# A change to a kernel

A Trainium2 kernel in raw Bass. Each change is traced through the code before it is run; then its result is given, and at the end why.

## The inputs

From the reference program:

~~~python
kernel_name = 'mk_macaron_d2_jaxref_r8_13ceb9'
~~~

The reference program's inputs, by name, type and shape:

~~~text
L0_attn_x: float32 [8, 256, 128]
L0_attn_w_qkv: float32 [384, 128]
L0_attn_b_qkv: float32 [384]
L0_attn_w_lepe: float32 [128, 1, 3]
L0_attn_b_lepe: float32 [128]
L0_ffn_router_w: float32 [64, 128]
L0_ffn_w_gate: float32 [64, 128, 96]
L0_ffn_w_up: float32 [64, 128, 96]
L0_ffn_w_down: float32 [64, 96, 128]
L0_ffn_ws_gate_up: float32 [128, 192]
L0_ffn_ws_down: float32 [96, 128]
L1_attn_Wq: float32 [128, 1024]
L1_attn_bq: float32 [1024]
L1_attn_Wk: float32 [128, 1024]
L1_attn_Wv: float32 [128, 1024]
L1_attn_Wproj: float32 [1024, 128]
L1_attn_bproj: float32 [128]
L1_attn_Wr: float32 [128, 160]
L1_attn_br: float32 [160]
L1_attn_b_nd: float32 [10, 128]
L1_ffn_Wg: float32 [128, 8]
L1_ffn_bg: float32 [8]
L1_ffn_W1: float32 [8, 128, 512]
L1_ffn_b1: float32 [8, 512]
L1_ffn_W2: float32 [8, 512, 128]
L1_ffn_b2: float32 [8, 128]
~~~

## The kernel

This version passes the check below. Parts that the changes do not touch are left out, as marked.

~~~python
from contextlib import ExitStack
import numpy as np
import concourse.bass as bass
from concourse import mybir
F32 = mybir.dt.float32
BF16 = mybir.dt.bfloat16
I32 = mybir.dt.int32
F32R = mybir.dt.float32r
ALU = mybir.AluOpType
ACT = mybir.ActivationFunctionType
AX = mybir.AxisListType
ds = bass.ds
P = 128
BATCH = 8
SEQ = 256
TOKENS = BATCH * SEQ
TILES = TOKENS // P
BLOCK = 512
EPS = 1e-5
E0, TOP0, F0, CAPACITY = 64, 8, 96, 64
E1, F1 = 8, 512
FC1 = F1 // P
class Chain:
    def __init__(self, sem, start=0):
        self.sem, self.n = sem, start
    def on(self, ins):
        self.n += 1
        ins.then_inc(self.sem, 1)
        return self.n
class Core:
    def __init__(self, nc, ctx):
        self.nc, self.ctx = nc, ctx
        self.stage_sems = []
        self.indirect_sems = [ctx.enter_context(nc.semaphore(f"indirect{i}")) for i in range(8)]
        self.indirect_counts = [0] * 8
    def sem(self, name):
        s = self.ctx.enter_context(self.nc.semaphore(name))
        self.stage_sems.append(s)
        return s
    def indirect(self, totals):
        own = [(self.indirect_sems[i], self.indirect_counts[i]) for i in range(len(totals))]
        for i, n in enumerate(totals):
            self.indirect_counts[i] += n
        return own
def wait_sent(eng, sent, n):
    sem, before = sent
    eng.wait_ge(sem, before + n)
def bcast(ap, n):
    return ap.unsqueeze(len(ap.shape)).to_broadcast(list(ap.shape) + [n])
def constants(core):
    nc, ctx = core.nc, core.ctx
    core.x = ctx.enter_context(nc.sbuf_tensor("x", [P, TILES, P], F32))
    core.ident = ctx.enter_context(nc.sbuf_tensor("ident", [P, P], F32))
    core.identb = ctx.enter_context(nc.sbuf_tensor("identb", [P, P], BF16))
    core.tri = ctx.enter_context(nc.sbuf_tensor("tri", [P, P], BF16))
    core.ones = ctx.enter_context(nc.sbuf_tensor("ones", [P, P], BF16))
    core.psum = ctx.enter_context(nc.psum_tensor("psum", [P, 8, 512], F32))
    core.bank = [core.psum[:, i, :] for i in range(8)]
    core.const_filled = core.sem("const_filled")
    core.const_ready = core.sem("const_ready")
    def pool(eng):
        eng.memset(core.ident[:, :], 0.0).then_inc(core.const_filled, 1)
        eng.memset(core.identb[:, :], 0.0).then_inc(core.const_filled, 1)
        eng.memset(core.tri[:, :], 1.0).then_inc(core.const_filled, 1)
        eng.memset(core.ones[:, :], 1.0).then_inc(core.const_ready, 1)
        eng.wait_ge(core.const_filled, 3)
        for m in (core.ident, core.identb):
            eng.affine_select(out=m[:, :], in_=m[:, :], compare_op=ALU.not_equal, fill=1.0,
                              base=0, pattern=[[-1, P]], channel_multiplier=1).then_inc(core.const_ready, 1)
        eng.affine_select(out=core.tri[:, :], in_=core.tri[:, :], compare_op=ALU.is_ge, fill=0.0,
                          base=0, pattern=[[1, P]], channel_multiplier=-1).then_inc(core.const_ready, 1)
    return pool
class LayerNorm:
    def __init__(self, core, ctx, name, xn=None):
        nc = core.nc
        self.core = core
        sb = lambda n, s, d=F32: ctx.enter_context(nc.sbuf_tensor(f"{name}_{n}", s, d))
        self.xn = sb("xn", [P, TILES, P]) if xn is None else xn
        self.xnT = sb("xnT", [P, TOKENS])
# ... lines 80 to 92 left out
    def vector(self, dve):
        c = Chain(self.chain)
        def step(ins):
            dve.wait_ge(c.sem, c.on(ins))
# ... lines 97 to 107 left out
        step(dve.tensor_tensor(t, rstd, rstd, ALU.mult))
        step(dve.tensor_tensor(t, t, ve, ALU.mult))
        step(dve.tensor_scalar(t, t, -0.5, 1.5, ALU.mult, ALU.add))
        step(dve.tensor_tensor(rstd, rstd, t, ALU.mult))
        for t in range(TILES):
            dve.tensor_scalar(self.xn[:, t, :], x[:, t, :], self.mean_var[:, t, 0:1], self.rstd[:, t:t + 1],
                              ALU.subtract, ALU.mult).then_inc(self.xn_ready, 1)
    def tensor(self, pe):
        for t in range(TILES):
            pe.wait_ge(self.xn_ready, t + 1)
            last = pe.transpose(self.ps[t // 4][:, P * (t % 4):P * (t % 4) + P], self.xn[:, t, :],
                                self.core.ident[:, :])
            if t % 4 == 3:
                last.then_inc(self.turned, 1)
    def scalar(self, act):
        act.wait_ge(self.var_ready, 1)
        act.activation(self.std[:, :], self.ve[:, :], ACT.Sqrt).then_inc(self.std_ready, 1)
        for q in range(4):
            act.wait_ge(self.turned, q + 1)
            act.activation(self.xnT[:, 512 * q:512 * q + 512], self.ps[q][:, :], ACT.Copy).then_inc(self.xnT_ready, 1)
# ... lines 128 to 133 left out
    pe.matmul(out, lhs[1], rhs[0], start=start, stop=False)
    pe.matmul(out, lhs[0], rhs[1], start=False, stop=False)
    return pe.matmul(out, lhs[0], rhs[0], start=False, stop=stop)
def mixture_one(core, name, ctx, w):
    nc = core.nc
# ... lines 139 to 151 stand in the diff
    rows = sb("rows", [P, K, TILES, ROW])
    ln = LayerNorm(core, ctx, name, xn=rows[:, 0, :, 0:P])
    empty = sb("empty", [P, ROW])
    wg = sb("wg", [P, E1])
    bg = sb("bg", [P, E1])
    logit = sb("logit", [P, TILES, 2 * E1])
    top = sb("top", [P, TILES, 8])
    repl = sb("repl", [P, TILES, 2 * E1])
    taken = sb("taken", [P, TILES, E1])
    sel = sb("sel", [P, TILES, E1], BF16)
# ... lines 162 to 177 stand in the diff
    lowp = sb("lowp", [P, TILES])
    slot = sb("slot", [P, K, TILES], I32)
    most = sb("most", [P, TILES])
    ex = sb("ex", [P, TILES, E1])
    total = sb("total", [P, TILES])
# ... lines 183 to 196 stand in the diff
    ps_logit = bank[7].rearrange("p (a n) -> p a n", a=4)
    ps_rank = bank[4][:, 0:P]
    ps_count = bank[5][:, 0:E1]
    sem = lambda n: core.sem(f"{name}_{n}")
    loaded = sem("loaded")
# ... lines 202 to 204 left out
    lower_ready = sem("lower_ready")
# ... lines 206 to 210 left out
    sel_ready = sem("sel_ready")
    chosen_ready = sem("chosen_ready")
    ranked = sem("ranked")
    counted = sem("counted")
    experts_ready = sem("experts_ready")
# ... lines 216 to 223 stand in the diff
    h_done = sem("h_done")
    relu_done = sem("relu_done")
    y_done = sem("y_done")
    y_ready = sem("y_ready")
    back_loaded = [sem(f"back_loaded{i}") for i in range(4)]
    def sync(sp):
        sp.dma_start(wg[:, :], w["Wg"]).then_inc(loaded, 16)
        sp.dma_start(bg[:, :], w["bg"].unsqueeze(0).to_broadcast([P, E1])).then_inc(loaded, 16)
        sp.wait_ge(empty_filled, 2)
# ... lines 233 to 259 stand in the diff
    def gpsimd(pool):
        pool.memset(empty[:, 0:P], 0.0).then_inc(empty_filled, 1)
        pool.iota(empty[:, P:ROW].bitcast(I32), [[0, ROW - P]], base=NOWHERE, channel_multiplier=0).then_inc(empty_filled, 1)
        pool.iota(rows[:, :, :, P:P + 1].rearrange("p k t n -> p k (t n)").bitcast(I32), [[1, K], [K, TILES]], base=0,
                  channel_multiplier=K * TILES).then_inc(numbered, 1)
# ... lines 265 to 273 stand in the diff
                           base=0, pattern=[[1, E1], [-1, E1]], channel_multiplier=0).then_inc(lower_ready, 1)
        pool.wait_ge(emptied, 16)
        pool.wait_ge(numbered, 2)
        pool.wait_ge(rows_doubled, 1)
        pool.wait_ge(slots_ready, 2)
        for k in range(K):
            for t in range(TILES):
                pool.indirect_dma_start(slots_dram[:, :], bass.IndirectOffsetOnAxis(ap=slot[:, k, t:t + 1], axis=0),
                                        rows[:, k, t, :], None, bounds_check=PASSES * SLOTS - 1,
# ... lines 283 to 293 stand in the diff
        for q in range(4):
            pe.wait_ge(ln.xnT_ready, q + 1)
            for i in range(4 * q, 4 * q + 4):
                last = pe.matmul(ps_logit[:, i // 4, E1 * (i % 4):E1 * (i % 4) + E1], ln.xnT[:, P * i:P * i + P],
                                 wg[:, :], start=True, stop=True)
# ... lines 299 to 304 stand in the diff
                             stop=(d == TILES - 1), skip_group_check=True)
# ... lines 306 to 334 stand in the diff
            if i + 1 < PASSES:
                turn(i + 1)
            hidden(i)
            if i >= 1:
                down(i - 1)
        down(PASSES - 1)
    def scalar(act):
        ln.scalar(act)
        act.wait_ge(ln.xn_ready, TILES)
# ... lines 344 to 357 stand in the diff
        def step(ins):
            dve.wait_ge(c_.sem, c_.on(ins))
        def over_tiles(ap):
            return ap.unsqueeze(1).to_broadcast([P, TILES, E1])
        dve.wait_ge(logits_done, 1)
        dve.wait_ge(absent_filled, 1)
        step(dve.tensor_tensor(logit[:, :, 0:E1].rearrange("p (a b) e -> p a b e", b=4),
                               ps_logit[:, :, 0:4 * E1].rearrange("p a (b e) -> p a b e", b=4),
                               bg[:, :].unsqueeze(1).unsqueeze(1).to_broadcast([P, 4, 4, E1]), ALU.add))
# ... lines 367 to 370 left out
        step(dve.memset(top[:, :, K:8], ABSENT))
        for t in range(TILES):
            last = dve.match_replace(repl[:, t, :], top[:, t, :], logit[:, t, :], TAKEN)
        step(last)
        dve.tensor_scalar(sel[:, :, :], repl[:, :, 0:E1], 1.0e38, None, ALU.is_gt).then_inc(sel_ready, 1)
        step(dve.tensor_scalar(taken[:, :, :], repl[:, :, 0:E1], 1.0e38, None, ALU.is_gt))
        step(dve.tensor_reduce(chosen_f[:, :], taken[:, :, :].rearrange("p t e -> p e t"), AX.X, ALU.add))
# ... lines 378 to 387 stand in the diff
        step(dve.tensor_scalar(offset[:, :], first_tile[:, :], float(SLOTS), None, ALU.mult))
        dve.wait_ge(ranked, 1)
        step(dve.tensor_tensor(place[:, :, :], ps_rank.rearrange("p (t e) -> p t e", e=E1), over_tiles(offset[:, :]),
                               ALU.add))
        step(dve.tensor_tensor(place[:, :, :], place[:, :, :], taken[:, :, :], ALU.mult))
        dve.tensor_reduce(both[:, :], place[:, :, :], AX.X, ALU.add)
        step(dve.tensor_reduce(high[:, :], place[:, :, :], AX.X, ALU.max))
        dve.tensor_scalar(slot[:, 1, :], high[:, :], -1.0, None, ALU.add).then_inc(slots_ready, 1)
        step(dve.tensor_tensor(lowp[:, :], both[:, :], high[:, :], ALU.subtract))
# ... lines 397 to 405 stand in the diff
        step(dve.tensor_reduce(den[:, :], ex[:, :, :], AX.X, ALU.add))
# ... lines 407 to 436 stand in the diff
                for t in range(4 * q, 4 * q + 4):
                    last = dve.scalar_tensor_tensor(core.x[:, t, :], back[:, t, k, :], weight[:, k, t:t + 1],
                                                    core.x[:, t, :], ALU.mult, ALU.add)
                step(last)
    return dict(sync=sync, gpsimd=gpsimd, tensor=tensor, scalar=scalar, vector=vector)
def mixture_zero(core, name, ctx, w):
    nc = core.nc
    sb = lambda n, s, d=F32: ctx.enter_context(nc.sbuf_tensor(f"{name}_{n}", s, d))
    ln = LayerNorm(core, ctx, name)
    bank = core.bank
# ... lines 447 to 449 left out
    WSLOTS = 10
    QUADS = E0 // WE
    CE = BLOCK // CAPACITY
# ... lines 453 to 461 left out
    ex = sb("ex", [P, TILES, E0])
# ... lines 463 to 465 left out
    base = sb("base", [P, TILES, E0])
# ... lines 467 to 471 left out
    count = sb("count", [1, 1], I32)
    zeros = sb("zeros", [P, BLOCK], BF16)
# ... lines 474 to 477 left out
    S = sb("S", [P, RING, BLOCK], BF16)
# ... lines 479 to 481 left out
    act_s = sb("act_s", [F0, 2, BLOCK])
    hT = sb("hT", [F0, 2, BLOCK])
# ... lines 484 to 489 left out
    ST = sb("ST", [P, RING, BLOCK])
    summed = sb("summed", [P, P])
    sem = lambda n: core.sem(f"{name}_{n}")
# ... lines 493 to 501 left out
    weights_ready = sem("weights_ready")
# ... lines 503 to 514 left out
    w_loaded = [sem(f"w_loaded{i}") for i in range(WSLOTS)]
# ... lines 516 to 520 left out
    y_done = sem("y_done")
# ... lines 522 to 540 left out
    def sync(sp):
# ... lines 542 to 544 left out
        sp.dma_start(number[:, :], w["slot_number"].unsqueeze(0).to_broadcast([P, CAPACITY])).then_inc(loaded, 16)
        for q in range(QUADS):
            s = q % WSLOTS
            if q >= WSLOTS:
                sp.wait_ge(y_done, q - WSLOTS + 1)
            sp.dma_start(wgu[s][:, :, :], w["gate_up"][:, WE * q:WE * q + WE, :]).then_inc(w_loaded[s], 16)
            sp.dma_start(wd[s][:, :, :], w["down"][:, WE * q:WE * q + WE, :]).then_inc(w_loaded[s], 16)
    def gpsimd(pool):
        pool.memset(zeros[:, :], 0.0).then_inc(filled, 1)
        pool.memset(place[:, TILES, :], 0.0).then_inc(filled, 1)
        for i, (value, rest, parts) in enumerate(three_parts):
            for k, (full, out) in enumerate(((value, rest), (rest, parts[2]))):
                pool.wait_ge(rounded, 2 * i + (k + 1))
                pool.tensor_tensor(out, full, parts[k], ALU.subtract).then_inc(cut, 1)
# ... lines 559 to 562 left out
    def tensor(pe):
# ... lines 564 to 571 left out
        def shared(q):
            gate, up = bank[2 * (q % 2)], bank[2 * (q % 2) + 1]
            xq = ln.xnT[:, BLOCK * q:BLOCK * q + BLOCK]
            if q >= 2:
                pe.wait_ge(sh_added, q - 1)
            pe.matmul(gate[0:F0, :], wsgu[:, 0:F0], xq, start=True, stop=True)
            pe.matmul(up[0:F0, :], wsgu[:, F0:2 * F0], xq, start=True, stop=True).then_inc(sh_gu, 1)
        def shared_out(q):
            pe.wait_ge(sh_h, q + 1)
            for t in range(4):
                last = pe.matmul(bank[2 * (q % 2)][:, P * t:P * t + P], hT[:, q % 2, P * t:P * t + P], wsd[:, :],
# ... lines 583 to 590 left out
        for h in range(2):
            m = mask[:, 8 * h:8 * h + 8, :].rearrange("p t e -> p (t e)")
            pe.matmul(bank[4 + h], core.tri[:, :], m, start=True, stop=True)
            last = pe.matmul(bank[6 + h], core.ones[:, :], m, start=True, stop=True)
# ... lines 595 to 602 left out
        n = pe.value_load(count[0:1, 0:1], min_val=1, max_val=TILES)
# ... lines 604 to 606 left out
        for half in range(2):
# ... lines 608 to 612 left out
            with pe.Fori(0, n) as t:
                for k in range(HALF):
                    pe.wait_ge(s_made[half], t * HALF + (k + 1))
                    for i in range(3):
                        pe.matmul(bank[k], xpart[:, i, ds(t, 1), :].rearrange("p t n -> p (t n)"), S[:, k, :],
                                  start=False, stop=False, skip_group_check=True)
                    for j in range(WP):
                        p = (half * HALF + k) * WP + j
                        rhs = wpart[:, ds(t, 1), 2 * p:2 * p + 2, :].rearrange("p t e i -> p (t e i)")
# ... lines 622 to 628 left out
        def gate_up(q):
            s = q % WSLOTS
            pe.wait_ge(w_loaded[s], 32 * (q // WSLOTS + 1))
# ... lines 632 to 639 left out
        def turn_hidden(q):
# ... lines 641 to 643 left out
            for j in range(2):
                last = pe.transpose(turned_bank(q)[:, P * j:P * j + P], hidden[:, q % 2, j, :], core.ident[:, :])
            last.then_inc(h_turned, 1)
        def down(q):
# ... lines 648 to 657 left out
            last.then_inc(y_done, 1)
# ... lines 659 to 696 left out
    def scalar(act):
        def copy(out, in_):
            return act.activation(out, in_, ACT.Copy)
# ... lines 700 to 703 left out
        act.activation(ex[:, :, :], ex[:, :, :], ACT.Exp).then_inc(exp_done, 1)
# ... lines 705 to 709 left out
        for q in range(4):
# ... lines 711 to 714 left out
            if q == 1:
                round_part(0, 1)
                act.wait_ge(weights_ready, 1)
# ... lines 718 to 721 left out
        n = act.value_load(count[0:1, 0:1], min_val=1, max_val=TILES)
        for k in range(2 * HALF):
            act.wait_ge(gathered, k + 1)
            act.activation(XT[:, BLOCK * k:BLOCK * k + BLOCK], bank[k % HALF], ACT.Copy).then_inc(xt_ready, 1)
# ... lines 726 to 738 left out
        with act.Fori(0, n) as t:
            for k in range(CHUNKS):
                act.wait_ge(c_turned, t * CHUNKS + (k + RING + 1))
                act.wait_ge(combined, t * CHUNKS + (k + 1))
                copy(ST[:, k % RING, :].bitcast(F32R), bank[k % RING].bitcast(BF16)[:, 0:BLOCK]).then_inc(st_ready, 1)
    def vector(dve):
        ln.vector(dve)
        c = Chain(chain)
        def step(ins):
            dve.wait_ge(c.sem, c.on(ins))
        def shared_hidden(q):
# ... lines 750 to 752 left out
            dve.tensor_tensor(hT[:, q % 2, :], act_s[:, q % 2, :], bank[2 * (q % 2) + 1][0:F0, :],
                              ALU.mult).then_inc(sh_h, 1)
        def shared_add(q):
            dve.wait_ge(sh_y, q + 1)
            xq = core.x[:, 4 * q:4 * q + 4, :]
            dve.scalar_tensor_tensor(xq, bank[2 * (q % 2)].rearrange("p (t n) -> p t n", n=P), 0.5, xq,
                                     ALU.mult, ALU.add).then_inc(sh_added, 1)
        most, den = (col[:, i, :] for i in range(2))
        dve.wait_ge(logits_done, 1)
        for h in range(2):
            lg = bank[4 + h].rearrange("p (t e) -> p t e", e=E0)
            step(dve.tensor_reduce(most[:, 8 * h:8 * h + 8], lg, AX.X, ALU.max))
            step(dve.tensor_tensor(ex[:, 8 * h:8 * h + 8, :], lg, bcast(most[:, 8 * h:8 * h + 8], E0), ALU.subtract))
        dve.sem_inc(shifted, 1)
        dve.wait_ge(exp_done, 1)
        for i in range(TILES):
            last = dve.max(top[:, i, :], ex[:, i, :])
        step(last)
        shared_hidden(0)
        for i in range(TILES):
            last = dve.match_replace(repl[:, i, :], top[:, i, :], ex[:, i, :], -1.0)
# ... lines 774 to 778 left out
        step(dve.scalar_tensor_tensor(weight[:, :, :], repl[:, :, :], 0.0, ex[:, :, :], ALU.is_lt, ALU.mult))
        step(dve.tensor_reduce(den, top[:, :, :], AX.X, ALU.add))
        step(dve.reciprocal(den, den))
        step(dve.tensor_scalar(den, den, 0.5, None, ALU.mult))
        step(dve.tensor_tensor(weight[:, :, :], weight[:, :, :], bcast(den, E0), ALU.mult))
        dve.sem_inc(weights_ready, 1)
# ... lines 785 to 787 left out
        step(dve.memset(base[:, 0, :], 0.0))
        for i in range(TILES - 1):
            tot = bank[6 + i // 8][:, E0 * (i % 8):E0 * (i % 8) + E0]
            step(dve.tensor_tensor(base[:, i + 1, :], base[:, i, :], tot, ALU.add))
        step(dve.tensor_reduce(room[:, 0, :], base[0:1, :, :], AX.X, ALU.min))
        step(dve.tensor_scalar(room[:, 1, :], room[:, 0, :], float(CAPACITY), None, ALU.is_lt))
        step(dve.tensor_reduce(count_f[:, :], room[:, 1, :], AX.X, ALU.add))
# ... lines 795 to 797 left out
        for h in range(2):
            cum = bank[4 + h].rearrange("p (t e) -> p t e", e=E0)
            bh = base[:, 8 * h:8 * h + 8, :]
            step(dve.tensor_tensor(bh, bh, cum, ALU.add))
        step(dve.scalar_tensor_tensor(base[:, :, :], base[:, :, :], float(CAPACITY), base[:, :, :], ALU.is_le, ALU.mult))
        step(dve.tensor_tensor(place[:, 0:TILES, :], base[:, :, :], mask[:, :, :], ALU.mult))
# ... lines 804 to 806 left out
        n = dve.value_load(count[0:1, 0:1], min_val=1, max_val=TILES)
        def make_chunk(t, k, slot):
            return dve.tensor_tensor(S[:, slot, :].rearrange("p (t e n) -> p t e n", t=1, n=CAPACITY),
                                     bcast(place[:, ds(t, 1), CE * k:CE * k + CE], CAPACITY),
                                     number[:, :].unsqueeze(1).unsqueeze(1).to_broadcast([P, 1, CE, CAPACITY]),
                                     ALU.is_equal)
# ... lines 813 to 820 left out
        step(dve.tensor_reduce(wboth[:, :, :], bank[4][:, 0:6 * PAIRS].rearrange("p (q e i) -> p q e i", e=2, i=3),
                               AX.X, ALU.add))
# ... lines 823 to 827 left out
        def take_hidden(q):
# ... lines 829 to 831 left out
            dve.tensor_tensor(hidden[:, q % 2, :, :], gate[:, q % 2, :, :], gate_up_bank(q)[:, :, F0:2 * F0],
                              ALU.mult).then_inc(h_ready, 1)
        def take_turned(q):
            dve.wait_ge(h_turned, q + 1)
            if q >= 2:
                dve.wait_ge(y_done, q - 1)
            dve.tensor_copy(hiddenT[:, q % 2, :], turned_bank(q)).then_inc(hT_ready, 1)
        def take_outputs(g):
            dve.wait_ge(y_done, 2 * g + 2)
# ... lines 841 to 843 left out
            dve.tensor_tensor(ys_group(g), y_bank(g).rearrange("p (q n) -> p q n", n=P), bcast(wslot[:, p], P),
                              ALU.mult).then_inc(ys_ready, 1)
# ... lines 846 to 856 left out
        with dve.Fori(0, n) as t:
# ... lines 858 to 862 left out
            dve.tensor_reduce(summed[:, :], bank[6][:, 0:2 * P].rearrange("p (i n) -> p n i", i=2), AX.X,
                              ALU.add).then_inc(sum_read, 1)
            dve.wait_ge(sum_read, t + 2)
            xt = core.x[:, ds(t, 1), :].rearrange("p t n -> p (t n)")
# ... lines 867 to 872 left out
def attention_zero(core, name, ctx, w):
    nc = core.nc
    sb = lambda n, s, d=F32: ctx.enter_context(nc.sbuf_tensor(f"{name}_{n}", s, d))
    ln = LayerNorm(core, ctx, name)
    bank = core.bank
    SCALE = float(1.0 / np.sqrt(D0))
# ... lines 879 to 892 left out
    vT = sb("vT", [P, BLOCK])
    lT = sb("lT", [P, TOKENS])
# ... lines 895 to 941 left out
    def sync(sp):
        sp.dma_start(wqkv[:, :, :], w["w_qkv"]).then_inc(loaded, 16)
        sp.dma_start(bqkv[:, :, :], w["b_qkv"].unsqueeze(0).to_broadcast([P, 3, P])).then_inc(loaded, 16)
# ... lines 945 to 949 left out
    def gpsimd(pool):
# ... lines 951 to 959 left out
        pool.affine_select(out=select[:, :, :], in_=select[:, :, :], compare_op=ALU.not_equal, fill=1.0, base=0,
                           pattern=[[-1, H0], [0, P]], channel_multiplier=1).then_inc(filled, 1)
        pool.wait_ge(filled, 8)
        pool.affine_select(out=select[:, :, :], in_=select[:, :, :], compare_op=ALU.not_equal, fill=1.0, base=-H0,
                           pattern=[[-1, H0], [0, P]], channel_multiplier=1).then_inc(consts, 1)
# ... lines 965 to 980 left out
    def stack_batch(copy, b):
        s = b % 2
        t = slice(2 * b, 2 * b + 2)
        for a, copies in enumerate((
# ... lines 985 to 987 left out
            for i, slots in copies:
# ... lines 989 to 991 left out
                last = copy(dst, src.unsqueeze(2).to_broadcast([P, 2 * H0, n, D0]))
# ... lines 993 to 1002 left out
    def tensor(pe):
# ... lines 1004 to 1042 left out
        def turn_out(b, s, g, following=False):
# ... lines 1044 to 1049 left out
            for qt in range(2):
                last = pe.transpose(bank[7][:, P * qt:P * qt + P], OT[:, g % 2, P * qt:P * qt + P], core.ident[:, :])
            last.then_inc(o_turned, 1)
        def turn_convolution(b, s):
            pe.wait_ge(o_added, b * 4 + 1)
            pe.wait_ge(v_staged, b + 1)
            for qt in range(2):
                last = pe.transpose(bank[7][:, P * qt:P * qt + P], lTs[s][:, P * qt:P * qt + P], core.ident[:, :])
# ... lines 1058 to 1092 left out
        for q in range(4):
# ... lines 1094 to 1104 left out
            pe.matmul(bank[7], wqkv[:, 2, :], ln.xnT[:, BLOCK * q:BLOCK * q + BLOCK],
# ... lines 1106 to 1131 left out
    def scalar(act):
        def copy(out, in_):
            return act.activation(out, in_, ACT.Copy)
# ... lines 1135 to 1151 left out
        for q in range(4):
# ... lines 1153 to 1158 left out
            act.activation(part[0][:, :, 4 * q:4 * q + 4, :], z[:, :, :, :], ACT.Copy).then_inc(rounded, 1)
            act.wait_ge(rest_ready, 2 * q + 1)
            act.activation(part[1][:, :, 4 * q:4 * q + 4, :], rest[:, :, :, :], ACT.Copy).then_inc(rounded, 1)
# ... lines 1162 to 1173 left out
    def vector(dve):
        ln.vector(dve)
        c = Chain(chain)
        def step(ins):
            dve.wait_ge(c.sem, c.on(ins))
        dve.wait_ge(loaded, 7 * 16)
        for q in range(4):
# ... lines 1181 to 1183 left out
            for i in range(2):
                step(dve.tensor_tensor(z[:, i, :, :], bank[4 + i].rearrange("p (t n) -> p t n", n=P),
                                       bqkv[:, i, :].unsqueeze(1).to_broadcast([P, 4, P]), ALU.add))
            dve.tensor_scalar(e[:, :, :, :], z[:, :, :, :], 0.0, None, ALU.min).then_inc(neg_ready, 1)
            step(dve.tensor_tensor(V[:, 4 * q:4 * q + 4, :], bank[6].rearrange("p (t n) -> p t n", n=P),
                                   bqkv[:, 2, :].unsqueeze(1).to_broadcast([P, 4, P]), ALU.add))
# ... lines 1190 to 1192 left out
            lq = lT[:, BLOCK * q:BLOCK * q + BLOCK]
# ... lines 1194 to 1242 left out
        def finish_group(b, s, g):
# ... lines 1244 to 1247 left out
            dve.tensor_tensor(attn[:, :, :, :], o[:, :, :, 0:D0], bcast(rden[:, :, :], D0), ALU.mult).then_inc(o_scaled, 1)
# ... lines 1249 to 1284 left out
RH = 8
ZW = 3 * SPAN
MASKED = 1e9
def attention_one(core, name, ctx, w):
    nc = core.nc
    sb = lambda n, s, d=F32: ctx.enter_context(nc.sbuf_tensor(f"{name}_{n}", s, d))
    ln = LayerNorm(core, ctx, name)
    bank = core.bank
    RSCALE = float(D1) ** -0.5
    GH = RH // 2
# ... lines 1295 to 1314 left out
    SLOTS = 4
# ... lines 1316 to 1324 left out
    flat = X1[0][:, :, :].rearrange("p h n -> p (h n)")
# ... lines 1326 to 1343 left out
    x_turned = [[core.sem(f"{name}_x_turned{i}{c}") for c in range(2)] for i in range(2)]
# ... lines 1345 to 1368 left out
        which, j = kind
# ... lines 1370 to 1372 left out
    def sync(sp):
# ... lines 1374 to 1378 left out
        sp.dma_start(bp_row[:, :], w["bproj"].unsqueeze(0).to_broadcast([P, P])).then_inc(loaded, 16)
# ... lines 1380 to 1387 left out
        for s in range(2):
            for q in range(2):
                rows = z[s][q].ap().rearrange("(p h n) -> p h n", h=H1, n=ZW)
                for side in ((2 * SPAN,), (0, 2 * SPAN))[q]:
                    sp.dma_start(rows[:, :, side:side + SPAN],
                                 pad[:, :].unsqueeze(1).to_broadcast([P, H1, SPAN])).then_inc(pads_written, 16)
        for b in range(BATCH):
            s = b % 2
            for c in range(2):
# ... lines 1397 to 1408 left out
                for q in range(2):
                    turned = bass.AP(z[s][q], RH * c * ZW + 2 * SPAN - 1 - SPAN * q,
                                     [[H1 * ZW - 1, P], [ZW, RH], [1, SPAN * (q + 1)]])
                    sp.dma_start((X0, X1)[q][s][:, heads, :], turned).then_inc(x_turned[s][c], 16)
    def gpsimd(pool):
# ... lines 1414 to 1420 left out
        def split(b):
            if b >= 2:
                pool.wait_ge(piece_done, (b - 1) * PIECES)
            full, high, rest = ln.xnT[:, SEQ * b:SEQ * b + SEQ], xs[0][:, b % 2, :], xs[1][:, b % 2, :]
            high_part(pool.tensor_copy, high, full).then_inc(xs_high, 1)
            pool.wait_ge(xs_high, b + 1)
            rest_part(pool, rest, full, high).then_inc(xs_ready, 1)
# ... lines 1428 to 1435 left out
    def normalise(eng, b, h):
# ... lines 1437 to 1440 left out
        eng.tensor_scalar(pr[:, o, P:3 * P], pr[:, o, P:3 * P], rinv[:, o, 1:2], None, ALU.mult).then_inc(pn_ready, 1)
# ... lines 1442 to 1553 left out
    def store_piece(eng, is_act, b, kind):
        which, j = kind
# ... lines 1556 to 1564 left out
        elif which == "G":
# ... lines 1566 to 1568 left out
            first = RH * c + GH * half
# ... lines 1570 to 1584 left out
    def scalar(act):
# ... lines 1586 to 1588 left out
        for raw, parts in cuts:
            high_part(lambda out, in_: act.activation(out, in_, ACT.Copy), parts[0], raw).then_inc(w_high, 1)
        act.wait_ge(prep, 2)
        def probabilities(n):
            o = n % SLOTS
            act.wait_ge(l_ready, n + 1)
            if n >= SLOTS:
                act.wait_ge(p_turned, n - SLOTS + 1)
# ... lines 1597 to 1600 left out
        def take_turned(n):
# ... lines 1602 to 1604 left out
            act.activation(PT[:, n % TSLOTS, :], bank[2 + n % 2][:, 0:3 * P], ACT.Copy).then_inc(pT_ready, 1)
        def take_values(m):
# ... lines 1607 to 1610 left out
            act.activation(AT[:, c, :], bank[4 + 3 * (c % 2)][:, 0:SEQ], ACT.Copy).then_inc(aT_ready, 1)
# ... lines 1612 to 1625 left out
    def vector(dve):
        ln.vector(dve)
        dve.wait_ge(loaded, LOADS * 16)
        dve.tensor_scalar(bq[:, 1, :], bq[:, 0, :], -RSCALE, None, ALU.mult).then_inc(prep, 1)
# ... lines 1630 to 1633 left out
        dve.tensor_tensor(core.x[:, :, :], core.x[:, :, :],
                          bp_row[:, :].unsqueeze(1).to_broadcast([P, TILES, P]), ALU.add).then_inc(prep, 1)
        dve.wait_ge(prep, 2)
        def logits(b, h):
# ... lines 1638 to 1640 left out
            if n >= SLOTS:
                dve.wait_ge(p_ready, n - SLOTS + 1)
            if h % RH == 0:
                dve.wait_ge(x_turned[s][h // RH], 32 * (b // 2 + 1))
# ... lines 1645 to 1649 left out
        def invert(b, h):
            n = b * H1 + h
            dve.wait_ge(p_ready, n + 1)
            if POOL_NORMALISES and n >= SLOTS:
                dve.wait_ge(pn_ready, n - SLOTS + 1)
            dve.reciprocal(rinv[:, n % SLOTS, :], sums[:, n % SLOTS, :]).then_inc(inv_ready, 1)
# ... lines 1656 to 1677 left out
        core = Core(nc, ctx)
# ... lines 1679 to 1737 left out
    step = np.exp(np.arange(0, D0, 2, dtype=np.float32) * np.float32(-np.log(10000.0) / D0))
# ... lines 1739 to 1774 left out
~~~

## The check

Each version is built for the chip and then run in the instruction-level simulator with its race detector on. The run must end, and the outputs must be finite and agree with the reference within bounds. A version can fail by a data race, a semaphore race, a deadlock, NaN or inf, wrong values, a read of memory that it has not written, or a refusal by the build. The simulator fills memory that was never written with NaN and refuses most reads of bytes that still belong to an earlier tile.

## Change 1, to the kernel above

~~~diff
--- before.py
+++ after.py
@@ -139,13 +139,13 @@
     sb = lambda n, s, d=F32: ctx.enter_context(nc.sbuf_tensor(f"{name}_{n}", s, d))
     bank = core.bank
     K = 2
-    SLOTS = 256
-    HALVES = SLOTS // P
+    SLOTS = P
     PASSES = K * TOKENS // SLOTS + E1 - 1
     ROW = 132
-    WBUF = 6
-    YBUF = 4
-    GROUPS = ((0, 1), (1, 4), (4, 12), (12, PASSES))
+    YBUF = 6
+    WBUF = 3
+    GROUPS = ((0, 2), (2, 8), (8, 22), (22, PASSES))
+    WARM = 18
     ABSENT = -3.0e38
     TAKEN = 3.0e38
     NOWHERE = 1 << 20
@@ -162,16 +162,21 @@
     chosen = sb("chosen", [P, E1], BF16)
     chosen_f = sb("chosen_f", [P, E1])
     lower = sb("lower", [P, E1, E1])
-    fill = sb("fill", [P, E1])
+    FULL = TOKENS // SLOTS
+    fill = sb("fill", [P, FULL])
+    full = sb("full", [P, E1, FULL])
     cmp = sb("cmp", [P, E1, E1])
     tiles_of = sb("tiles_of", [P, E1])
     first_tile = sb("first_tile", [P, E1])
     end_tile = sb("end_tile", [P, E1])
     offset = sb("offset", [P, E1])
-    tile_number = sb("tile_number", [1, PASSES])
-    tile_cmp = sb("tile_cmp", [1, PASSES, E1])
-    tile_sum = sb("tile_sum", [1, PASSES])
+    tile_number = sb("tile_number", [P, PASSES])
+    expert_number = sb("expert_number", [P, E1])
+    tile_cmp = sb("tile_cmp", [P, PASSES, E1])
+    tile_pick = sb("tile_pick", [P, PASSES, E1])
+    tile_sum = sb("tile_sum", [P, PASSES])
     tile_expert = sb("tile_expert", [1, PASSES], I32)
+    tile_bias = sb("tile_bias", [P, FC1, PASSES])
     place = sb("place", [P, TILES, E1])
     both = sb("both", [P, TILES])
     high = sb("high", [P, TILES])
@@ -183,14 +188,15 @@
     den = sb("den", [P, TILES])
     part = sb("part", [P, TILES, E1])
     weight = sb("weight", [P, K, TILES])
-    w1 = [sb(f"w1_{i}", [P, F1]) for i in range(WBUF)]
-    w2 = [sb(f"w2_{i}", [P, FC1, P]) for i in range(WBUF)]
-    b1 = [sb(f"b1_{i}", [P, FC1]) for i in range(WBUF)]
-    b2 = [sb(f"b2_{i}", [P, P]) for i in range(WBUF)]
-    xin = sb("xin", [P, PASSES * HALVES, ROW])
+    w12 = sb("w12", [P, E1, 2 * F1])
+    wt = [sb(f"wt{i}", [P, 2 * F1]) for i in range(WBUF)]
+    b1 = sb("b1", [P, E1, FC1])
+    b2 = sb("b2", [E1, P])
+    exT = sb("exT", [E1, TOKENS])
+    xin = sb("xin", [P, PASSES, ROW])
     xT = sb("xT", [P, 2, SLOTS])
     hT = sb("hT", [P, 2, FC1, SLOTS])
-    y = [sb(f"y{i}", [P, HALVES, P]) for i in range(YBUF)]
+    y = [sb(f"y{i}", [P, P]) for i in range(YBUF)]
     back = sb("back", [P, TILES, K, P])
     slots_dram = nc.dram_tensor(f"{name}_slots_dram", [PASSES * SLOTS, ROW], F32)
     back_dram = nc.dram_tensor(f"{name}_back_dram", [K * TOKENS, P], F32)
@@ -216,8 +222,15 @@
     slots_ready = sem("slots_ready")
     shifted = sem("shifted")
     exp_done = sem("exp_done")
-    rows_sent, *y_sent = core.indirect([16 * K * TILES] + [16 * HALVES * len(range(s, PASSES, YBUF)) for s in range(YBUF)])
-    w_loaded = [sem(f"w_loaded{i}") for i in range(WBUF)]
+    rows_sent, *y_sent = core.indirect([16 * K * TILES] + [16 * len(range(s, PASSES, YBUF)) for s in range(YBUF)])
+    w_loaded = sem("w_loaded")
+    weights_ready = sem("weights_ready")
+    copied = sem("copied")
+    ex_turned = sem("ex_turned")
+    exT_ready = sem("exT_ready")
+    b2_done = sem("b2_done")
+    b2_added = sem("b2_added")
+    bias_ready = sem("bias_ready")
     x_loaded = [sem(f"x_loaded{i}") for i in range(len(GROUPS))]
     x_turned = sem("x_turned")
     xT_ready = sem("xT_ready")
@@ -233,27 +246,18 @@
         per = PASSES * SLOTS // P
         sp.dma_start(slots_dram[:, :].rearrange("(p r) n -> p r n", p=P),
                      empty[:, :].unsqueeze(1).to_broadcast([P, per, ROW])).then_inc(emptied, 16)
-        sp.wait_ge(experts_ready, 1)
-        def weights(i):
-            s = i % WBUF
-            if i >= WBUF:
-                sp.wait_ge(y_ready, i - WBUF + 1)
-                sp.wait_ge(relu_done, FC1 * (i - WBUF + 1))
-            e = sp.value_load(tile_expert[0:1, i:i + 1], min_val=0, max_val=E1 - 1)
-            sp.dma_start(w1[s][:, :], w["W1"][ds(e, 1)].rearrange("a d f -> d (a f)")).then_inc(w_loaded[s], 16)
-            sp.dma_start(b1[s][:, :], w["b1"][:, ds(e, 1), :].rearrange("p a c -> p (a c)")).then_inc(w_loaded[s], 16)
-            sp.dma_start(w2[s][:, :, :], w["W2"][ds(e, 1)].rearrange("a (c p) d -> p (a c) d", p=P)).then_inc(w_loaded[s], 16)
-            sp.dma_start(b2[s][:, :], w["b2"][ds(e, 1), :].to_broadcast([P, P])).then_inc(w_loaded[s], 16)
-        for i in range(WBUF):
-            weights(i)
+        sp.dma_start(b1[:, :, :], w["b1"]).then_inc(w_loaded, 16)
+        sp.dma_start(b2[:, :], w["b2"]).then_inc(w_loaded, 16)
+        for e in range(E1):
+            sp.dma_start(w12[:, e, 0:F1], w["W1"][e]).then_inc(w_loaded, 16)
+            sp.dma_start(w12[:, e, F1:2 * F1].rearrange("p (c d) -> p c d", d=P),
+                         w["W2"][e].rearrange("(c p) d -> p c d", p=P)).then_inc(w_loaded, 16)
         wait_sent(sp, rows_sent, 16 * K * TILES)
         for g, (first, end) in enumerate(GROUPS):
-            sp.dma_start(xin[:, HALVES * first:HALVES * end, :], slots_dram[SLOTS * first:SLOTS * end, :]
+            sp.dma_start(xin[:, first:end, :], slots_dram[SLOTS * first:SLOTS * end, :]
                          .rearrange("(a p) n -> p a n", p=P)).then_inc(x_loaded[g], 16)
-        for i in range(WBUF, PASSES):
-            weights(i)
         for s in range(YBUF):
-            wait_sent(sp, y_sent[s], 16 * HALVES * len(range(s, PASSES, YBUF)))
+            wait_sent(sp, y_sent[s], 16 * len(range(s, PASSES, YBUF)))
         rows_back = back_dram[:, :].rearrange("(p t k) d -> p t k d", p=P, k=K)
         for q in range(4):
             sp.dma_start(back[:, 4 * q:4 * q + 4, :, :], rows_back[:, 4 * q:4 * q + 4, :, :]).then_inc(back_loaded[q], 16)
@@ -265,9 +269,11 @@
         pool.memset(rows[:, :, :, P + 1:ROW], 0.0).then_inc(numbered, 1)
         pool.memset(logit[:, :, E1:2 * E1], ABSENT).then_inc(absent_filled, 1)
         pool.memset(lower[:, :, :], 1.0).then_inc(lower_filled, 1)
-        pool.iota(fill[:, :], [[SLOTS, E1]], base=0, channel_multiplier=0,
+        pool.iota(fill[:, :], [[SLOTS, FULL]], base=0, channel_multiplier=0,
                   allow_small_or_imprecise_dtypes=True).then_inc(lower_ready, 1)
         pool.iota(tile_number[:, :], [[1, PASSES]], base=0, channel_multiplier=0,
+                  allow_small_or_imprecise_dtypes=True).then_inc(lower_ready, 1)
+        pool.iota(expert_number[:, :], [[1, E1]], base=0, channel_multiplier=0,
                   allow_small_or_imprecise_dtypes=True).then_inc(lower_ready, 1)
         pool.wait_ge(lower_filled, 1)
         pool.affine_select(out=lower[:, :, :], in_=lower[:, :, :], compare_op=ALU.is_gt, fill=0.0,
@@ -283,11 +289,10 @@
                                         oob_is_err=False).then_inc(rows_sent[0], 16)
         for i in range(PASSES):
             pool.wait_ge(y_ready, i + 1)
-            for a in range(HALVES):
-                pool.indirect_dma_start(back_dram[:, :],
-                                        bass.IndirectOffsetOnAxis(ap=xin[:, HALVES * i + a, P:P + 1].bitcast(I32), axis=0),
-                                        y[i % YBUF][:, a, :], None, bounds_check=K * TOKENS - 1,
-                                        oob_is_err=False).then_inc(y_sent[i % YBUF][0], 16)
+            pool.indirect_dma_start(back_dram[:, :],
+                                    bass.IndirectOffsetOnAxis(ap=xin[:, i, P:P + 1].bitcast(I32), axis=0),
+                                    y[i % YBUF][:, :], None, bounds_check=K * TOKENS - 1,
+                                    oob_is_err=False).then_inc(y_sent[i % YBUF][0], 16)
     def tensor(pe):
         ln.tensor(pe)
         pe.wait_ge(loaded, 32)
@@ -299,6 +304,7 @@
         last.then_inc(logits_done, 1)
         pe.wait_ge(sel_ready, 1)
         flat = sel[:, :, :].rearrange("p t e -> p (t e)")
+        sel_flat = flat.unsqueeze(1).to_broadcast([P, 4, P])
         pe.matmul(ps_rank, core.tri[:, :], flat, start=True, stop=False, skip_group_check=True)
         for d in range(1, TILES):
             last = pe.matmul(ps_rank[:, E1 * d:P], core.ones[:, :], flat[:, 0:E1 * (TILES - d)], start=False,
@@ -306,29 +312,45 @@
         last.then_inc(ranked, 1)
         pe.wait_ge(chosen_ready, 1)
         pe.matmul(ps_count, core.ones[:, :], chosen[:, :], start=True, stop=True).then_inc(counted, 1)
+        pe.wait_ge(weights_ready, 1)
+        for t in range(TILES):
+            last = pe.transpose(bank[t // 4][0:E1, P * (t % 4):P * (t % 4) + P], ex[:, t, :], core.ident[:, :])
+            if t % 4 == 3:
+                last.then_inc(ex_turned, 1)
+        pe.wait_ge(w_loaded, 16 * (2 + 2 * E1))
+        for q in range(4):
+            pe.wait_ge(exT_ready, q + 1)
+            for t in range(4 * q, 4 * q + 4):
+                last = pe.matmul(bank[q][:, P * (t % 4):P * (t % 4) + P], exT[:, P * t:P * t + P], b2[:, :], start=True,
+                                 stop=True)
+            last.then_inc(b2_done, 1)
+        wait_sent(pe, rows_sent, 16 * (K * TILES - 4))
+        for i in range(WARM):
+            pe.matmul(bank[4], core.ones[:, :], sel_flat, start=True, stop=True)
         def turn(i):
             pe.wait_ge(x_loaded[next(g for g, (_, end) in enumerate(GROUPS) if i < end)], 16)
             if i >= 2:
                 pe.wait_ge(xT_ready, i - 1)
-            for a in range(HALVES):
-                last = pe.transpose(bank[6 + i % 2][:, P * a:P * a + P], xin[:, HALVES * i + a, 0:P], core.ident[:, :])
-            last.then_inc(x_turned, 1)
+            pe.transpose(bank[6 + i % 2][:, 0:P], xin[:, i, 0:P], core.ident[:, :]).then_inc(x_turned, 1)
         def hidden(i):
-            pe.wait_ge(w_loaded[i % WBUF], 64 * (i // WBUF + 1))
             pe.wait_ge(xT_ready, i + 1)
+            pe.wait_ge(copied, i + 1)
+            if i < 2:
+                pe.wait_ge(b2_added, i + 1)
+            else:
+                pe.wait_ge(relu_done, FC1 * (i - 1))
             for c in range(FC1):
-                if i >= 2:
-                    pe.wait_ge(relu_done, FC1 * (i - 2) + (c // 2 * 2 + 2))
-                pe.matmul(bank[2 * (i % 2) + c // 2][:, SLOTS * (c % 2):SLOTS * (c % 2) + SLOTS],
-                          w1[i % WBUF][:, P * c:P * c + P], xT[:, i % 2, :], start=True, stop=True).then_inc(h_done, 1)
+                last = pe.matmul(bank[i % 2][:, P * c:P * c + P], wt[i % WBUF][:, P * c:P * c + P], xT[:, i % 2, :],
+                                 start=True, stop=True)
+            last.then_inc(h_done, 1)
         def down(i):
             if i >= 2:
                 pe.wait_ge(y_ready, i - 1)
-            pe.wait_ge(relu_done, FC1 * (i + 1))
-            for a in range(HALVES):
-                for c in range(FC1):
-                    last = pe.matmul(bank[4 + i % 2][:, P * a:P * a + P], hT[:, i % 2, c, P * a:P * a + P],
-                                     w2[i % WBUF][:, c, :], start=(c == 0), stop=(c == FC1 - 1))
+            for c in range(FC1):
+                pe.wait_ge(relu_done, FC1 * i + c + 1)
+                last = pe.matmul(bank[4 + i % 2][:, 0:P], hT[:, i % 2, c, :],
+                                 wt[i % WBUF][:, F1 + P * c:F1 + P * c + P],
+                                 start=(c == 0), stop=(c == FC1 - 1))
             last.then_inc(y_done, 1)
         turn(0)
         for i in range(PASSES):
@@ -344,14 +366,17 @@
         act.activation(rows[:, 1, :, 0:P], rows[:, 0, :, 0:P], ACT.Copy).then_inc(rows_doubled, 1)
         act.wait_ge(shifted, 1)
         act.activation(ex[:, :, :], ex[:, :, :], ACT.Exp).then_inc(exp_done, 1)
+        for q in range(4):
+            act.wait_ge(ex_turned, q + 1)
+            act.activation(exT[:, BLOCK * q:BLOCK * q + BLOCK], bank[q][0:E1, :], ACT.Copy).then_inc(exT_ready, 1)
+        act.wait_ge(bias_ready, 1)
         for i in range(PASSES):
-            act.wait_ge(w_loaded[i % WBUF], 64 * (i // WBUF + 1))
             if i >= 2:
                 act.wait_ge(y_done, i - 1)
+            act.wait_ge(h_done, i + 1)
             for c in range(FC1):
-                act.wait_ge(h_done, FC1 * i + (c // 2 * 2 + 2))
-                act.activation(hT[:, i % 2, c, :], bank[2 * (i % 2) + c // 2][:, SLOTS * (c % 2):SLOTS * (c % 2) + SLOTS],
-                               ACT.Relu, bias=b1[i % WBUF][:, c:c + 1]).then_inc(relu_done, 1)
+                act.activation(hT[:, i % 2, c, :], bank[i % 2][:, P * c:P * c + P], ACT.Relu,
+                               bias=tile_bias[:, c, i:i + 1]).then_inc(relu_done, 1)
     def vector(dve):
         ln.vector(dve)
         c_ = Chain(chain)
@@ -378,10 +403,10 @@
         dve.tensor_copy(chosen[:, :], chosen_f[:, :]).then_inc(chosen_ready, 1)
         dve.tensor_tensor(ex[:, :, :], logit[:, :, 0:E1], bcast(most[:, :], E1), ALU.subtract).then_inc(shifted, 1)
         dve.wait_ge(counted, 1)
-        dve.wait_ge(lower_ready, 3)
-        step(dve.tensor_tensor(cmp[:, :, :], bcast(ps_count, E1), fill[:, :].unsqueeze(1).to_broadcast([P, E1, E1]),
-                               ALU.is_gt))
-        step(dve.tensor_reduce(tiles_of[:, :], cmp[:, :, :], AX.X, ALU.add))
+        dve.wait_ge(lower_ready, 4)
+        step(dve.tensor_tensor(full[:, :, :], bcast(ps_count, FULL),
+                               fill[:, :].unsqueeze(1).to_broadcast([P, E1, FULL]), ALU.is_gt))
+        step(dve.tensor_reduce(tiles_of[:, :], full[:, :, :], AX.X, ALU.add))
         step(dve.tensor_tensor(cmp[:, :, :], lower[:, :, :], tiles_of[:, :].unsqueeze(1).to_broadcast([P, E1, E1]),
                                ALU.mult))
         step(dve.tensor_reduce(first_tile[:, :], cmp[:, :, :], AX.X, ALU.add))
@@ -397,9 +422,10 @@
         dve.tensor_scalar(slot[:, 0, :], lowp[:, :], -1.0, None, ALU.add).then_inc(slots_ready, 1)
         step(dve.tensor_tensor(end_tile[:, :], first_tile[:, :], tiles_of[:, :], ALU.add))
         step(dve.tensor_tensor(tile_cmp[:, :, :], bcast(tile_number[:, :], E1),
-                               end_tile[0:1, :].unsqueeze(1).to_broadcast([1, PASSES, E1]), ALU.is_ge))
+                               end_tile[:, :].unsqueeze(1).to_broadcast([P, PASSES, E1]), ALU.is_ge))
         step(dve.tensor_reduce(tile_sum[:, :], tile_cmp[:, :, :], AX.X, ALU.add))
-        dve.tensor_scalar(tile_expert[:, :], tile_sum[:, :], float(E1 - 1), None, ALU.min).then_inc(experts_ready, 1)
+        step(dve.tensor_scalar(tile_sum[:, :], tile_sum[:, :], float(E1 - 1), None, ALU.min))
+        dve.tensor_copy(tile_expert[:, :], tile_sum[0:1, :]).then_inc(experts_ready, 1)
         dve.wait_ge(exp_done, 1)
         step(dve.tensor_reduce(total[:, :], ex[:, :, :], AX.X, ALU.add))
         step(dve.tensor_tensor(ex[:, :, :], ex[:, :, :], taken[:, :, :], ALU.mult))
@@ -407,30 +433,54 @@
         step(dve.scalar_tensor_tensor(den[:, :], total[:, :], 1e-9, den[:, :], ALU.mult, ALU.add))
         step(dve.reciprocal(den[:, :], den[:, :]))
         step(dve.tensor_scalar(den[:, :], den[:, :], 0.5, None, ALU.mult))
-        step(dve.tensor_tensor(ex[:, :, :], ex[:, :, :], bcast(den[:, :], E1), ALU.mult))
+        dve.tensor_tensor(ex[:, :, :], ex[:, :, :], bcast(den[:, :], E1), ALU.mult).then_inc(weights_ready, 1)
+        dve.wait_ge(weights_ready, 1)
         for k, where in ((1, high), (0, lowp)):
             step(dve.tensor_tensor(part[:, :, :], place[:, :, :], bcast(where[:, :], E1), ALU.is_equal))
             step(dve.tensor_tensor(part[:, :, :], part[:, :, :], ex[:, :, :], ALU.mult))
             step(dve.tensor_reduce(weight[:, k, :], part[:, :, :], AX.X, ALU.add))
+        step(dve.tensor_tensor(tile_cmp[:, :, :], bcast(tile_sum[:, :], E1),
+                               expert_number[:, :].unsqueeze(1).to_broadcast([P, PASSES, E1]), ALU.is_equal))
+        dve.wait_ge(w_loaded, 16 * (2 + 2 * E1))
+        for c in range(FC1):
+            step(dve.tensor_tensor(tile_pick[:, :, :], tile_cmp[:, :, :],
+                                   b1[:, :, c].unsqueeze(1).to_broadcast([P, PASSES, E1]), ALU.mult))
+            ins = dve.tensor_reduce(tile_bias[:, c, :], tile_pick[:, :, :], AX.X, ALU.add)
+            if c < FC1 - 1:
+                step(ins)
+        ins.then_inc(bias_ready, 1)
+        for q in range(4):
+            dve.wait_ge(b2_done, q + 1)
+            xq = core.x[:, 4 * q:4 * q + 4, :]
+            dve.tensor_tensor(xq, xq, bank[q].rearrange("p (t d) -> p t d", d=P), ALU.add).then_inc(b2_added, 1)
+        dve.wait_ge(experts_ready, 1)
+        expert = [dve.value_load(tile_expert[0:1, i:i + 1], min_val=0, max_val=E1 - 1) for i in range(PASSES)]
         def xT_out(i):
             dve.wait_ge(x_turned, i + 1)
             if i >= 2:
-                dve.wait_ge(h_done, FC1 * (i - 1))
+                dve.wait_ge(h_done, i - 1)
             dve.tensor_copy(xT[:, i % 2, :], bank[6 + i % 2][:, 0:SLOTS]).then_inc(xT_ready, 1)
         def y_out(i):
             dve.wait_ge(y_done, i + 1)
-            dve.wait_ge(w_loaded[i % WBUF], 64 * (i // WBUF + 1))
             if i >= YBUF:
-                wait_sent(dve, y_sent[i % YBUF], 16 * HALVES * (i // YBUF))
-            dve.tensor_tensor(y[i % YBUF][:, :, :], bank[4 + i % 2][:, 0:SLOTS].rearrange("p (a d) -> p a d", d=P),
-                              b2[i % WBUF][:, :].unsqueeze(1).to_broadcast([P, HALVES, P]), ALU.add).then_inc(y_ready, 1)
+                wait_sent(dve, y_sent[i % YBUF], 16 * (i // YBUF))
+            dve.tensor_copy(y[i % YBUF][:, :], bank[4 + i % 2][:, 0:P]).then_inc(y_ready, 1)
+        def take_weights(i):
+            if i >= WBUF:
+                dve.wait_ge(y_done, i - WBUF + 1)
+            dve.tensor_copy(wt[i % WBUF][:, :], w12[:, ds(expert[i], 1), :].rearrange("p a n -> p (a n)")).then_inc(copied, 1)
+        for i in range(WBUF):
+            take_weights(i)
         xT_out(0)
         for i in range(PASSES):
             if i + 1 < PASSES:
                 xT_out(i + 1)
+            if i >= 1 and i - 1 + WBUF < PASSES:
+                take_weights(i - 1 + WBUF)
             if i >= 1:
                 y_out(i - 1)
         y_out(PASSES - 1)
+        dve.wait_ge(b2_added, 4)
         for q in range(4):
             dve.wait_ge(back_loaded[q], 16)
             for k in range(K):
~~~

### Trace

1. The hunks, in order.
 - Constants: `SLOTS = P`, so PASSES = 4096//128 + 7 = 39. YBUF is 6, WBUF is 3, and GROUPS and `WARM = 18` are new.
 - Buffers: `fill` is [P,16]. `full`, `expert_number`, `tile_pick` and `tile_bias` are new. The tile tables grow to 128 partitions. `w12`, `wt`, `exT` and single `b1`/`b2` replace the per-pass weight slots.
 - Semaphores: one `w_loaded` and seven new names.
 - sync: loads all weights statically. gpsimd: a third counting iota and one scatter per pass.
 - tensor: `ex` transposes into banks 0-3, a b2 product, warm matmuls into bank 4, new hidden/down.
 - scalar: `exT` copies, relu with `tile_bias`. vector: tile bias, b2 added to `core.x`, `value_load` of 39 experts, `take_weights`.

2. Space. Replaced buffers before: w1+w2 24576, b2 3072, xin 23·2·132·4 = 24288, xT 2048, hT 8192, y 4096, about 66 KB. After: w12 32768, wt 12288, exT 8192, xin 39·132·4 = 20592, xT 1024, hT 4096, y 3072, b1 and b2 640, about 83 KB. Small tables add some 3 KB. With rows 16896, back 16384, xnT 8192 and x 8192, the sum of these is about 132 KiB, below the roughly 208 KiB usable if the stage owns its tensors. The stage's allocation context is in left-out lines.

3. Indirect semaphores. `core.indirect([...])` now receives 1 + 6 = 7 totals and Core owns 8. `range(s, 39, 6)` has 7 members for s = 0..2 and 6 for the rest, 39 in all. This matches one scatter per pass.

4. Tile arithmetic. `full` compares a count with 0,128,…,1920. The reduction is ceil(count/128), at most 16, since an expert receives at most 2048 tokens. At most 32+7 tiles are needed, so 39 suffices. `tile_sum` counts experts whose `end_tile` is not past the tile and is clamped to 7. `tile_expert` is written by `dve.tensor_copy(... tile_sum[0:1, :])`, which increments `experts_ready`. Each step waits on its chain. `lower_ready` now has four increments (three iotas, one affine_select), and the wait is for 4.

5. Weight loads. DMAs on `w_loaded`: b1, b2, and two for each of 8 experts, 18·16 = 288. Both PE and DVE wait for `16 * (2 + 2 * E1)` = 288, the full total, so completion order does not matter. The old slices fix W1 as [8,128,512], W2 as [8,512,128], b1 as [P,8,4] and b2 as [8,128]; the new shapes agree. The DMAs wait on nothing downstream, so removing the SP wait on `experts_ready` loses no order. DVE now makes that wait before `value_load`.

6. Is `ex` final when PE transposes it? DVE's last write to `ex` increments `weights_ready`, PE waits for it, and later DVE uses only read `ex`. Banks 0-3: if LN's turned tiles lay there, ACT had finished them, because PE waited `xnT_ready` 4 before the logits. ACT copies `bank[q][0:E1, :]` after `ex_turned` q+1, and PE rewrites bank q only after `exT_ready` q+1. The product exT.T @ b2 is the sum of 0.5-scaled weights times b2, equal to the term formerly inside y. DVE adds it to `core.x` after `b2_done` and waits `b2_added` 4 before the final accumulation.

7. Bias. For c = 0..2 the reduces are stepped; the last increments `bias_ready`. `tile_pick` is rewritten only after the preceding reduce is waited for. ACT waits `bias_ready` once and reads `tile_bias[:, c, i:i+1]`, a [P,1] operand. DVE posts this before waiting on `b2_done`, while ACT serves `exT` first, so there is no cycle there.

8. Warm matmuls. `pe.matmul(bank[4], core.ones[:, :], sel_flat, ...)` overwrites `ps_rank`. DVE read it when forming `place`, a stepped operation long before `weights_ready`. The output is 512 fp32, one bank. The moving operand is [P,4,128] with a zero step, bf16, 512 columns. Nothing reads the result, and down(0) restarts bank 4 on the same engine.

9. The warm wait is `wait_sent(pe, rows_sent, 16 * (K * TILES - 4))`, 448 of 512. Could different increments meet it? All 32 scatters share this semaphore and can be in flight together; the Trainium skill says DMAs on one engine are not ordered in completion, so 448 does not identify which 28 landed. No PE instruction depends on them: the warm matmuls read only `ones` and `sel`, and xin is read after `x_loaded`, which SP issues after the full 512. No data access hangs on the ambiguity. Whether the detector reports the bare wait is not shown by the code; this remains a live risk for C.

10. Pipeline, first trips. DVE copies wt0..2 (copied = 3), then makes xT 0 and 1. PE: turn(0), turn(1), hidden(0) with xT_ready 1, copied 1, b2_added 1. At i=1: turn(2) needs xT_ready 1; hidden(1); down(0) needs relu_done 1..4. DVE at i=1: xT_out(2) needs x_turned 3 and h_done 1; take_weights(3) needs y_done 1, from down(0); y_out(0). PE at i=3: hidden(3) needs copied 4 and relu_done 8; down(2) needs y_ready 1. All are already on their way.

11. Middle and last trips. At i=20, take_weights(22) waits y_done 20, which is down(19), issued by PE in its trip 20 after hidden(20), needing copied 21, made at DVE trip 18. No cycle. wt slot 22%3 = 1 was last read by down(19), covered. The last copy is pass 38 at i=36. y_out(38) follows y_done 39. y slot reuse at i=6 waits 16·1, at i=38 16·6, each with only the older scatters of that slot issued.

12. PSUM. hidden uses banks 0/1; i<2 waits `b2_added`, later trips wait `relu_done` 4(i-1). Down uses banks 4/5 behind y_ready i-1; turn uses 6/7 behind xT_ready i-1. hT reuse is covered by y_done i-1 on ACT. Each bank's reader has finished before PE writes again.

13. Registers. 39 values from `dve.value_load` stay live on one engine, against 23 successive loads on SP before. The Trainium skill does not say how many fit, so a refusal cannot be derived.

14. Weighing. Data, PSUM and counts close everywhere traced. The riskiest new access is take_weights overwriting `wt[i % WBUF]`, closed by `dve.wait_ge(y_done, i - WBUF + 1)`. The partial `rows_sent` wait is the main residual, then register pressure. Since the partial wait guards no data, a pass is the likelier forecast.

Verdict before the run: it passes the check (chance of passing: 60 in 100).

### Result

The version failed with a semaphore race.

~~~text
SemaphoreRace: PE (I-4640) waits for semaphore $100 indirect0 >= 448, which can be met by Pool (I-924) (incremented it to 16), Pool (I-927) (incremented it to 32), Pool (I-930) (incremented it to 48), Pool (I-933) (incremented it to 64), Pool (I-936) (incremented it to 80), Pool (I-939) (incremented it to 96), Pool (I-942) (incremented it to 112), Pool (I-945) (incremented it to 128), Pool (I-948) (incremented it to 144), Pool (I-951) (incremented it to 160), Pool (I-954) (incremented it to 176), Pool (I-957) (incremented it to 192), Pool (I-960) (incremented it to 208), Pool (I-963) (incremented it to 224), Pool (I-966) (incremented it to 240), Pool (I-969) (incremented it to 256), Pool (I-972) (incremented it to 272), Pool (I-975) (incremented it to 288), Pool (I-978) (incremented it to 304), Pool (I-981) (incremented it to 320), Pool (I-984) (incremented it to 336), Pool (I-987) (incr
~~~

## Trying a fix

Step 9 found it: the wait of PE I-4640 for `indirect0 >= 448` counts 28 of 32 unordered Pool scatters on one semaphore. The printed list is cut. Putting the last four on the spare eighth semaphore makes 448 unambiguous and keeps the warm-up point; SP must then wait for both totals.

~~~diff
--- before.py
+++ after.py
@@ -223,5 +223,6 @@
     shifted = sem("shifted")
     exp_done = sem("exp_done")
-    rows_sent, *y_sent = core.indirect([16 * K * TILES] + [16 * len(range(s, PASSES, YBUF)) for s in range(YBUF)])
+    rows_sent, last_sent, *y_sent = core.indirect([16 * (K * TILES - 4), 16 * 4] +
+                                                  [16 * len(range(s, PASSES, YBUF)) for s in range(YBUF)])
     w_loaded = sem("w_loaded")
     weights_ready = sem("weights_ready")
@@ -253,5 +254,6 @@
             sp.dma_start(w12[:, e, F1:2 * F1].rearrange("p (c d) -> p c d", d=P),
                          w["W2"][e].rearrange("(c p) d -> p c d", p=P)).then_inc(w_loaded, 16)
-        wait_sent(sp, rows_sent, 16 * K * TILES)
+        wait_sent(sp, rows_sent, 16 * (K * TILES - 4))
+        wait_sent(sp, last_sent, 16 * 4)
         for g, (first, end) in enumerate(GROUPS):
             sp.dma_start(xin[:, first:end, :], slots_dram[SLOTS * first:SLOTS * end, :]
@@ -287,5 +289,6 @@
                 pool.indirect_dma_start(slots_dram[:, :], bass.IndirectOffsetOnAxis(ap=slot[:, k, t:t + 1], axis=0),
                                         rows[:, k, t, :], None, bounds_check=PASSES * SLOTS - 1,
-                                        oob_is_err=False).then_inc(rows_sent[0], 16)
+                                        oob_is_err=False).then_inc(
+                                            (rows_sent if k * TILES + t < K * TILES - 4 else last_sent)[0], 16)
         for i in range(PASSES):
             pool.wait_ge(y_ready, i + 1)
~~~

All 28 increments on `rows_sent` are now needed for 448, so no other scatter can meet the PE wait. SP still waits for all 32 before it reads `slots_dram`. Two row totals and six `y_sent` totals use exactly the eight semaphores. The partial `y_sent` waits are ordered by `y_ready`. The remaining risk is a fault in left-out lines or one hidden by the first. Chance of passing: 88 in 100.

The patched version passed the check.

The run confirms that the race is gone and that no hidden fault fails the check; the patched version was not run on a chip. The patch cures the fault: 448 can now mean only the first 28 scatters. It keeps the early warm-up but takes the last free semaphore of the eight in `Core`. By the same rule, letting PE wait for all 512 should also do, at the price of warming up only after the last four scatters; that form was not run.

## Why change 1 failed

The rule comes from the check's message: increments that nothing orders must not be able to meet a wait in different combinations. An increment that a wait does not count is safe when it is ordered after the wait or after the counted increments, and the last four scatters were ordered after neither. Before the change, only SP's wait for the full total stood on the row scatters in the printed lines, and it needs every increment.

On a chip this wait guards no data. The warm matmuls read `core.ones` and `sel_flat`, write `bank[4]`, and nothing reads that result; `turn` waits `x_loaded`, which follows SP's full wait. Only the checker objects; this is not run on a chip.

The trace in hindsight. Step 9 reached the exact line and the right numbers, then left it as a mere risk: "No data access hangs on the ambiguity. Whether the detector reports the bare wait is not shown by the code". It treated data dependence as the test, although the check lists a semaphore race separately from a data race. The printed scatter loop, with no wait between its increments, was enough to settle it. Step 14 then ranked this certain fault as a residual and forecast a pass.

Step 3 counted 7 totals for 8 semaphores correctly, which left the one that the patched version uses. Step 11 held the `y_sent` waits safe, and they are: each slot's later scatter follows `y_ready` of a pass whose `y_out` waited for the earlier ones, so the count there is exact.

To carry over. When a change adds a wait on a DMA semaphore, compare its threshold with the sum of all increments that can be in flight there; a threshold below that sum, with nothing ordering the DMAs, is a semaphore race under this checker even if the wait serves only timing.
